# A change to a kernel

A Trainium2 kernel in Tile. Each change is traced through the code before it is run; then its result is given, and at the end why.

## The inputs

From the reference program:

~~~python
kernel_name = 'mk_seq_preln_d1_jaxref_r4_938cf9'
~~~

The reference program's inputs, by name, type and shape:

~~~text
L0_attn_hidden_states: float32 [8, 512, 512]
L0_attn_wq_a: float32 [384, 512]
L0_attn_q_norm_w: float32 [384]
L0_attn_wq_b: float32 [3072, 384]
L0_attn_wkv_a: float32 [192, 512]
L0_attn_kv_norm_w: float32 [128]
L0_attn_wkv_b: float32 [4096, 128]
L0_attn_wo: float32 [512, 2048]
L0_ffn_gate_w: float32 [512, 1536]
L0_ffn_up_w: float32 [512, 1536]
L0_ffn_down_w: float32 [1536, 512]
L0_ffn_gate_scale: float32 [1536]
L0_ffn_up_scale: float32 [1536]
L0_ffn_down_scale: float32 [512]
~~~

## The kernel

This version passes the check below.

~~~python
from collections import defaultdict
from contextlib import ExitStack
import concourse.bass as bass
import concourse.tile as tile
from concourse import mybir
from concourse.masks import make_identity
from concourse._compat import with_exitstack
F32 = mybir.dt.float32
F32R = mybir.dt.float32r
U32 = mybir.dt.uint32
AF = mybir.ActivationFunctionType
ALU = mybir.AluOpType
AX = mybir.AxisListType
PSUM = bass.MemoryType.PSUM
P = 128
B, S, H = 8, 512, 512
NT = S // P
NC = H // P
NH = 16
DN, DR, DV = 128, 64, 128
RQ, RKV = 384, 128
NR = RQ // P
G = 4
NG = NH // G
SCALE = float(1.0 / (DN + DR) ** 0.5)
EPS_RMS = 1e-6
EPS_LN = 1e-5
I = 1536
NI = I // P
Q = 32
NQ = P // Q
RL = RQ + RKV + DR
def round_e4m3fn(nc, out, w, pool):
    n = w.shape[1]
    m = pool.tile([P, n], F32, tag="tmp", name="q_m")
    nc.vector.tensor_scalar(
        m.bitcast(U32), w.bitcast(U32), 0x7F800000, None, ALU.bitwise_and
    )
    nc.vector.tensor_scalar(m, m, 2.0**-6, 1.5 * 2.0**20, ALU.max, ALU.mult)
    r = pool.tile([P, n], F32, tag="tmp", name="q_r")
    nc.gpsimd.tensor_tensor(r, w, m, ALU.add)
    nc.gpsimd.tensor_tensor(r, r, m, ALU.subtract)
    def rest():
        nc.vector.scalar_tensor_tensor(m, r, 2.0**128 / 464.0**2, r, ALU.mult, ALU.mult)
        nc.vector.scalar_tensor_tensor(out, m, 0.0, r, ALU.mult, ALU.add)
    return rest
class Layer:
    def __init__(self, ctx, tc, ins, out):
        self.tc, self.nc, self.ins, self.out = tc, tc.nc, ins, out
        nc = self.nc
        self.wp = ctx.enter_context(tc.tile_pool(name="w", bufs=1))
        self.xp = ctx.enter_context(tc.tile_pool(name="x", bufs=2))
        self.dram = dram = ctx.enter_context(tc.tile_pool(name="scratch", bufs=1, space=bass.MemoryType.DRAM))
        self.ident = self.wp.tile([P, P], F32, tag="ident", name="ident")
        make_identity(nc, self.ident)
        self.eps_ln = self.wp.tile([P, 1], F32, tag="eps_ln", name="eps_ln")
        nc.gpsimd.memset(self.eps_ln, EPS_LN)
        self.eps_rms = self.wp.tile([P, 1], F32, tag="eps_rms", name="eps_rms")
        nc.gpsimd.memset(self.eps_rms, EPS_RMS)
        self.x2 = [dram.tile([P, NT, H], F32, tag=f"x2_{b}", name=f"x2_{b}") for b in range(B)]
        self.ffn_w = {}
        self.scratch = {
            (w, i // n): dram.tile([P, n, H], F32R, tag=f"{w}d{i // n}", name=f"{w}d{i // n}")
            for w, n in (("wg", 3), ("wu", 4), ("wd", 4))
            for i in range(0, NI, n)
        }
        self.size = {"wg": 3, "wu": 4, "wd": 4}
    def load_w(self, name, src=None, pool=None, tag=None):
        src = self.ins[name] if src is None else src
        t = (pool or self.wp).tile(list(src.shape), F32, tag=tag or name, name=name)
        self.nc.sync.dma_start(t, src)
        return t
    def load_ffn(self, w, k, pool, tag):
        n = self.size[w]
        t = pool.tile([P, n, H], F32R, tag=tag, name=f"{w}{k}")
        self.nc.sync.dma_start(t.bitcast(F32), self.scratch[w, k].bitcast(F32))
        for j in range(n):
            self.ffn_w[w, k * n + j] = t[:, j, :]
    def ln_stats(self, x, small):
        nc = self.nc
        st = small.tile([P, NT, 6], F32, tag="ln_st", name="ln_st")
        mv = small.tile([P, NT, 2], F32, tag="ln_mv", name="ln_mv")
        for t in range(NT):
            nc.vector.bn_stats(st[:, t, :], x[:, t, :])
            nc.vector.bn_aggr(mv[:, t, :], st[:, t, :])
        sd = small.tile([P, NT], F32, tag="ln_sd", name="ln_sd")
        rstd = small.tile([P, NT], F32, tag="ln_rstd", name="ln_rstd")
        nc.scalar.activation(sd, mv[:, :, 1], AF.Sqrt, bias=self.eps_ln)
        nc.vector.reciprocal(rstd, sd)
        return mv, rstd
    def ln_apply(self, x, stats, t, work, bufs=None):
        mv, rstd = stats
        xn = work.tile([P, H], F32, tag="xn", name="xn", bufs=bufs)
        self.nc.vector.tensor_scalar(
            xn, x[:, t, :], mv[:, t, 0:1], rstd[:, t : t + 1], ALU.subtract, ALU.mult
        )
        return xn
    def ln_transposed(self, xn, psum):
        nc = self.nc
        pt = psum.tile([P, NC, P], F32, tag="t", name="ln_pt")
        for c in range(NC):
            nc.tensor.transpose(pt[:, c, :], xn[:, c * P : (c + 1) * P], self.ident)
        return pt
    def ffn_normed(self, x, small, work, psum, bufs=None):
        nc = self.nc
        yh = self.xp.tile([P, NC, S], F32R, tag="lat", name="yh")
        yl = self.wp.tile([P, NC, S], F32R, tag="tok", name="yl")
        got = {}
        def stats():
            got["ln"] = self.ln_stats(x, small)
        def apply(t):
            got[t] = self.ln_apply(x, got["ln"], t, work, bufs)
        def transpose(t):
            pt = self.ln_transposed(got.pop(t), psum)
            q = slice(t * P, (t + 1) * P)
            nc.scalar.copy(yh[:, :, q], pt)
            nc.vector.tensor_tensor(yl[:, :, q], pt, yh[:, :, q], ALU.subtract)
        return stats, apply, transpose, (yh, yl)
    def attention(self):
        tc, nc, ins, wp, xp = self.tc, self.nc, self.ins, self.wp, self.xp
        with ExitStack() as ctx:
            fp = ctx.enter_context(tc.tile_pool(name="a_f", bufs=2))
            hp = ctx.enter_context(tc.tile_pool(name="a_h", bufs=2))
            sp = ctx.enter_context(tc.tile_pool(name="a_s", bufs=4))
            ps_mm = ctx.enter_context(tc.tile_pool(name="ps_mm", bufs=2, space=PSUM))
            ps_sc = ctx.enter_context(tc.tile_pool(name="ps_sc", bufs=4, space=PSUM))
            ps_t = ctx.enter_context(tc.tile_pool(name="ps_t", bufs=1, space=PSUM))
            ps_av = ctx.enter_context(tc.tile_pool(name="ps_av", bufs=1, space=PSUM))
            def load_x(src):
                x = xp.tile([P, NT, H], F32, tag="x", name="x")
                for t in range(NT):
                    nc.sync.dma_start(x[:, t, :], src[:, t, :])
                return x
            def hidden(b):
                return ins["hid"][b].rearrange("(t p) h -> p t h", p=P)
            xs = {0: load_x(hidden(0))}
            wlr = self.load_w("wlr")
            qnw, knw, knr = self.load_w("qnw"), self.load_w("knw"), self.load_w("knr")
            nc.gpsimd.tensor_scalar(knr, knr, SCALE, None, ALU.mult)
            cs_s = None
            wqp_s, wa_s, wvo_s = [], [], []
            fold = {}
            def load_q(h):
                g, j = divmod(h, G)
                fold["q", h] = (
                    self.load_w("wqn", ins["wqn"][g][:, j], fp), self.load_w("wkn", ins["wkn"][g][:, j], fp)
                )
                if j == 0:
                    wqp_s.append(self.load_w(f"wqp{g}", ins["wqp"][g]))
            def load_o(h):
                g, j = divmod(h, G)
                fold["o", h] = (
                    self.load_w("wv", ins["wv"][g][:, j], fp), self.load_w("wo", ins["wo"][g][:, j], fp)
                )
            def fold_q(h):
                g, j = divmod(h, G)
                wqn, wkn = fold.pop(("q", h))
                if j == 0:
                    wa_s.append(wp.tile([P, G, NR, RKV], F32, tag=f"wa{g}", name=f"wa{g}"))
                    wqp = wqp_s[g]
                    for r in range(NR):
                        nc.gpsimd.tensor_scalar(
                            wqp[:, r, :], wqp[:, r, :], qnw[:, r : r + 1], None, ALU.mult
                        )
                ps = ps_mm.tile([P, NR, RKV], F32, tag="mm", name="wa_ps")
                for r in range(NR):
                    nc.tensor.matmul(
                        ps[:, r, :], wqn[:, r * P : (r + 1) * P], wkn, start=True, stop=True
                    )
                for r in range(NR):
                    nc.vector.scalar_tensor_tensor(
                        wa_s[g][:, j, r, :], ps[:, r, :], qnw[:, r : r + 1], knr, ALU.mult, ALU.mult
                    )
            def fold_o(h):
                g, j = divmod(h, G)
                wv, wo = fold.pop(("o", h))
                if j == 0:
                    wvo_s.append(wp.tile([P, G, H], F32, tag=f"wvo{g}", name=f"wvo{g}"))
                ps = ps_mm.tile([P, H], F32, tag="mm", name="wvo_ps")
                nc.tensor.matmul(ps, wv, wo, start=True, stop=True)
                nc.scalar.activation(wvo_s[g][:, j, :], ps, AF.Identity, scale=knw)
            def round_piece(w, i, half):
                n = self.size[w]
                cols = slice(half * H // 2, (half + 1) * H // 2)
                got = {}
                def load():
                    got["raw"] = fp.tile([P, H // 2], F32, tag="wo", name="raw")
                    nc.sync.dma_start(got["raw"], ins[w][i][:, cols])
                def first():
                    got["done"] = fp.tile([P, H // 2], F32R, tag="wo", name="done")
                    got["rest"] = round_e4m3fn(nc, got["done"], got["raw"], sp)
                def store():
                    nc.sync.dma_start(
                        self.scratch[w, i // n][:, i % n, cols].bitcast(F32), got["done"].bitcast(F32)
                    )
                return load, first, lambda: got["rest"](), store
            swap = [i ^ 1 for i in range(32)]
            def rope(pe, scale):
                out = sp.tile([P, S], F32, tag="tmp", name="roped")
                sw = sp.tile([P, S], F32, tag="tmp", name="rope_sw")
                own = sp.tile([P, S], F32, tag="tmp", name="rope_own")
                nc.vector.stream_shuffle(sw, pe, swap)
                nc.vector.scalar_tensor_tensor(own, pe, scale, cs_s[:, 0, :], ALU.mult, ALU.mult)
                nc.vector.scalar_tensor_tensor(sw, sw, scale, cs_s[:, 1, :], ALU.mult, ALU.mult)
                nc.gpsimd.tensor_tensor(out, own, sw, ALU.add)
                return out
            state = {}
            def latents(b):
                x = xs[b]
                lat = xp.tile([P, NR + 1, S], F32, tag="lat", name=f"lat_{b}")
                kvt = hp.tile([P, NT, RKV], F32, tag="kvt", name=f"kvt_{b}")
                kpe = hp.tile([P, 2, S], F32R, tag="kpe", name=f"kpe_{b}")
                tok = wp.tile([P, NT, RQ + 2 * DR], F32, tag="tok", name=f"tok_{b}")
                ss = sp.tile([P, 2, NT], F32, tag="ss", name="ss", bufs=1)
                rms = sp.tile([P, 2, NT], F32, tag="rms", name="rms", bufs=1)
                got = {}
                def stats():
                    got["ln"] = self.ln_stats(x, sp)
                def apply(t):
                    got[t] = self.ln_apply(x, got["ln"], t, hp, 1)
                def transpose_x(t):
                    pt = self.ln_transposed(got.pop(t), ps_t)
                    got["xT"] = hp.tile([P, NC, P], F32, tag="xT", name="xT", bufs=1)
                    nc.scalar.copy(got["xT"], pt)
                def project_x(t):
                    xT = got["xT"]
                    for k, (lo, hi, n) in enumerate(((0, RQ, RQ), (RQ, RL, RKV))):
                        ps = ps_mm.tile([P, hi - lo], F32, tag="mm", name="lr_ps")
                        for c in range(NC):
                            nc.tensor.matmul(
                                ps, xT[:, c, :], wlr[:, c, lo:hi], start=c == 0, stop=c == NC - 1
                            )
                        if k == 0:
                            nc.vector.tensor_copy(tok[:, t, :RQ], ps)
                        else:
                            nc.vector.tensor_copy(kvt[:, t, :], ps[:, :RKV])
                            for d in (RQ, RQ + DR):
                                nc.vector.tensor_copy(tok[:, t, d : d + DR], ps[:, RKV:])
                        nc.scalar.activation(
                            ps[:, :n], ps[:, :n], AF.Square, accum_out=ss[:, k, t : t + 1]
                        )
                def norms():
                    for k, n in enumerate((RQ, RKV)):
                        nc.scalar.activation(
                            rms[:, k, :], ss[:, k, :], AF.Sqrt, bias=self.eps_rms, scale=1.0 / n
                        )
                    nc.vector.reciprocal(rms, rms)
                def scale(t):
                    nc.vector.tensor_scalar(
                        tok[:, t, :RQ], tok[:, t, :RQ], rms[:, 0, t : t + 1], None, ALU.mult
                    )
                    nc.vector.tensor_scalar(
                        kvt[:, t, :], kvt[:, t, :], rms[:, 1, t : t + 1], None, ALU.mult
                    )
                def transpose_l(t):
                    pt = ps_t.tile([P, NR + 1, P], F32, tag="t", name="lat_pt")
                    for r in range(NR):
                        nc.tensor.transpose(pt[:, r, :], tok[:, t, r * P : (r + 1) * P], self.ident)
                    nc.tensor.transpose(pt[:, NR, :], kvt[:, t, :], self.ident)
                    nc.scalar.copy(lat[:, :, t * P : (t + 1) * P], pt)
                def rotary():
                    pt = ps_t.tile([P, NT, P], F32, tag="t", name="kpe_pt")
                    for t in range(NT):
                        nc.tensor.transpose(pt[:, t, :], tok[:, t, RQ:], self.ident)
                    r = rope(pt.rearrange("p t s -> p (t s)"), SCALE)
                    nc.scalar.copy(kpe[:, 0, :], r)
                    nc.gpsimd.tensor_tensor(kpe[:, 1, :], r, kpe[:, 0, :], ALU.subtract)
                call = lambda f, t: lambda: f(t)
                both = lambda f, g, t: lambda: (f(t), g(t + 1) if t + 1 < NT else None)
                work = [stats, call(apply, 0)]
                for t in range(NT):
                    work += [both(transpose_x, apply, t), call(project_x, t)]
                work += [norms, call(scale, 0)]
                work += [both(transpose_l, scale, t) for t in range(NT)]
                work += [rotary]
                return work, (lat, kvt, kpe)
            def project(b, h):
                lat = state["latents", b][0]
                g, j = divmod(h, G)
                rotated = None
                if h % 2 == 0:
                    pj = j // 2
                    ps = ps_mm.tile([P, S], F32, tag="mm", name="qpe_ps")
                    for r in range(NR):
                        nc.tensor.matmul(
                            ps, wqp_s[g][:, r, pj * P : (pj + 1) * P], lat[:, r, :], start=r == 0, stop=r == NR - 1
                        )
                    rotated = rope(ps, 1.0)
                ps = ps_mm.tile([P, S], F32, tag="mm", name="qn_ps")
                for r in range(NR):
                    nc.tensor.matmul(ps, wa_s[g][:, j, r, :], lat[:, r, :], start=r == 0, stop=r == NR - 1)
                qn = hp.tile([P, S], F32, tag="qn", name="qn")
                nc.scalar.copy(qn, ps)
                def parts():
                    if h % 2 == 0:
                        qpe = hp.tile([P, 2, S], F32R, tag="qpe", name="qpe")
                        for k in range(2):
                            own, other = slice(k * DR, (k + 1) * DR), slice((1 - k) * DR, (2 - k) * DR)
                            nc.scalar.copy(qpe[own, k, :], rotated[own])
                            nc.vector.tensor_tensor(
                                qpe[other, k, :], rotated[own], qpe[own, k, :], ALU.subtract
                            )
                        state["pair"] = qpe
                    state["head", b, h] = qn, state["pair"]
                return parts
            def scores(b, h, t, block):
                qn, qpe = state["head", b, h]
                lat, _, kpe = state["latents", b]
                q = slice(t * P, (t + 1) * P)
                sc = ps_sc.tile([P, S], F32, tag="sc", name="sc")
                nc.tensor.matmul(sc, qn[:, q], lat[:, NR, :], start=True, stop=False)
                for part in range(2):
                    nc.tensor.matmul(sc, qpe[:, h % 2, q], kpe[:, part, :], start=False, stop=part == 1)
                nmax = sp.tile([P, 1], F32, tag="nmax", name="nmax")
                nc.vector.tensor_reduce(nmax, sc, AX.X, ALU.max, negate=True)
                pr = hp.tile([P, S], F32, tag="pr", name="pr")
                den = sp.tile([P, 1], F32, tag="den", name="den")
                nc.scalar.activation(pr, sc, AF.Exp, bias=nmax, accum_out=den)
                def rest():
                    rden = sp.tile([P, 1], F32, tag="rden", name="rden")
                    nc.vector.reciprocal(rden, den)
                    nc.vector.tensor_scalar(pr, pr, rden, None, ALU.mult)
                    i = t % 2 * Q
                    nc.vector.transpose(
                        block[:, :, :, i : i + Q].rearrange("p c k i -> p k c i"),
                        pr.rearrange("p (k c j) -> p k c j", c=NQ, j=Q),
                    )
                return rest
            def transposed(block, prT, half):
                way = self.dram.tile([NQ, Q, NQ, NT * 2 * Q], F32, tag="way", name="way", bufs=4)
                nc.sync.dma_start(way.rearrange("a j c x -> (a j) c x"), block.rearrange("p c k i -> p c (k i)"))
                for c in range(NQ):
                    nc.sync.dma_start(
                        prT[c * Q : (c + 1) * Q, half].rearrange("j a k i -> j a (k i)"),
                        way[:, :, c].rearrange("a j x -> j a x"),
                    )
            def attend(b, h, prT):
                del state["head", b, h]
                kvt = state["latents", b][1]
                av = ps_av.tile([P, S], F32, tag="av", name="av")
                for kt in range(NT):
                    nc.tensor.matmul(av, kvt[:, kt, :], prT[:, :, :, kt, :], start=kt == 0, stop=kt == NT - 1)
                o = hp.tile([P, S], F32, tag="o", name="o", bufs=5)
                nc.scalar.copy(
                    o.rearrange("p (u t a i) -> p u t a i", u=2, t=2, i=Q),
                    av.rearrange("p (u a t i) -> p u t a i", u=2, t=2, i=Q),
                )
                state["o", b, h] = o
            def output(b, g):
                x = xs[b]
                o = [state.pop(("o", b, g * G + j)) for j in range(G)]
                def tile(t):
                    ps = ps_mm.tile([P, H], F32, tag="mm", name="wo_ps")
                    for j in range(G):
                        nc.tensor.matmul(
                            ps, o[j][:, t * P : (t + 1) * P], wvo_s[g][:, j, :], start=j == 0, stop=j == G - 1
                        )
                    nc.vector.tensor_tensor(x[:, t, :], x[:, t, :], ps, ALU.add)
                def store():
                    if g == NG - 1:
                        nc.sync.dma_start(self.x2[b], x)
                return [lambda t=t: tile(t) for t in range(NT)] + [store]
            later = defaultdict(list)
            steps = [(b, h, t) for b in range(B) for h in range(NH) for t in range(NT)]
            at = {step: i for i, step in enumerate(steps)}
            work, state["latents", 0] = latents(0)
            for f in work[:-1]:
                f()
            load_q(0)
            fold_q(0)
            cs_s = self.load_w("cs")
            work[-1]()
            project(0, 0)()
            load_q(1)
            fold_q(1)
            load_q(2)
            for h in range(NH):
                if h + 2 < NH:
                    later[at[0, h, 0]].append(lambda h=h: fold_q(h + 2))
                if h + 3 < NH:
                    later[at[0, h, 1]].append(lambda h=h: load_q(h + 3))
                later[at[0, h, 0]].append(lambda h=h: load_o(h))
                later[at[0, h, 3]].append(lambda h=h: fold_o(h))
            todo = [(w, i) for i in range(NI) for w in ("wg", "wu")] + [("wd", i) for i in range(NI)]
            for k, (w, i, half) in enumerate((w, i, half) for w, i in todo for half in range(2)):
                b, n = divmod(k, 12)
                i0 = at[b + 1, n + 2, 3]
                for d, f in zip((-2, 0, 1, 3), round_piece(w, i, half)):
                    later[i0 + d].append(f)
            def prepare(b):
                xs[b] = load_x(hidden(b))
                work, made = latents(b)
                state["latents", b] = made
                i = at[b - 1, 4, 0]
                for f in work:
                    later[i].append(f)
                    i += 2
                assert i < at[b - 1, NH - 1, 0]
            def prepare_ffn():
                self.fx = load_x(self.x2[0])
                stats, apply, transpose, self.y = self.ffn_normed(self.fx, sp, hp, ps_t, 1)
                i = at[B - 1, 4, 0]
                later[i].append(stats)
                for t in range(NT):
                    later[i + 2 + 4 * t].append(lambda t=t: apply(t))
                    later[i + 4 + 4 * t].append(lambda t=t: transpose(t))
                for g in range(NG):
                    later[at[B - 1, G * g + 3, 1]].append(
                        lambda g=g: self.load_ffn("wg", g, wp, f"wa{g}")
                    )
                for g in range(NG - 1):
                    later[at[B - 1, G * g + 7, 0]].append(
                        lambda g=g: self.load_ffn("wu", g, wp, f"wvo{g}")
                    )
            for b in range(1, B):
                later[at[b - 1, 2, 0]].append(lambda b=b: prepare(b))
            later[at[B - 1, 2, 0]].append(prepare_ffn)
            prT = block = None
            for i, (b, h, t) in enumerate(steps):
                if t == 0:
                    prT = hp.tile([P, 2, NQ, NT, 2 * Q], F32, tag="prT", name="prT")
                if t % 2 == 0:
                    block = hp.tile([P, NQ, NT, 2 * Q], F32, tag="block", name="block")
                later[i + 1].insert(0, scores(b, h, t, block))
                if t % 2 == 1:
                    later[i + 1].insert(1, lambda block=block, prT=prT, t=t: transposed(block, prT, t // 2))
                if t == NT - 1:
                    later[i + 5].append(lambda b=b, h=h, prT=prT: attend(b, h, prT))
                    if h % G == G - 1:
                        later[i + 6].append(
                            lambda b=b, g=h // G, i=i: [
                                later[i + n].append(f) for n, f in zip((7, 8, 11, 12, 13), output(b, g))
                            ]
                        )
                if t == 1 and i + NT - 1 < len(steps):
                    later[i].append(
                        lambda i=i: later[i + 1].append(project(*steps[i + NT - 1][:2]))
                    )
                for f in later.pop(i, ()):
                    f()
            while later:
                for f in later.pop(min(later)):
                    f()
            self.load_ffn("wd", 0, wp, f"wvo{NG - 1}")
    def ffn(self):
        tc, nc, ins, xp = self.tc, self.nc, self.ins, self.xp
        with ExitStack() as ctx:
            wp = ctx.enter_context(tc.tile_pool(name="f_w", bufs=1))
            qp = ctx.enter_context(tc.tile_pool(name="f_q", bufs=2))
            ps_g = ctx.enter_context(tc.tile_pool(name="ps_g", bufs=2, space=PSUM))
            ps_u = ctx.enter_context(tc.tile_pool(name="ps_u", bufs=2, space=PSUM))
            ps_d = ctx.enter_context(tc.tile_pool(name="ps_d", bufs=2, space=PSUM))
            ps_t = ctx.enter_context(tc.tile_pool(name="ps_ft", bufs=2, space=PSUM))
            gs, us, ds = (self.load_w(k, pool=wp) for k in ("gs", "us", "ds"))
            for k in range(1, NI // 4):
                self.load_ffn("wd", k, wp, f"wd{k}")
            w = self.ffn_w
            x, y = self.fx, self.y
            for b in range(B):
                x_next = None
                if b + 1 < B:
                    x_next = xp.tile([P, NT, H], F32, tag="x", name="fx")
                    nc.sync.dma_start(x_next, self.x2[b + 1])
                    stats, apply, transpose, y_next = self.ffn_normed(x_next, qp, qp, ps_t)
                fh = wp.tile([P, NI, S], F32R, tag="fh", name="fh")
                fl = wp.tile([P, NI, S], F32R, tag="fl", name="fl")
                for i in range(NI):
                    pg = ps_g.tile([P, S], F32, tag="g", name="pg")
                    pu = ps_u.tile([P, S], F32, tag="u", name="pu")
                    for ps, name in ((pg, "wg"), (pu, "wu")):
                        for c in range(NC):
                            for k in range(2):
                                nc.tensor.matmul(
                                    ps,
                                    w[name, i][:, c * P : (c + 1) * P],
                                    y[k][:, c, :],
                                    start=c == 0 and k == 0,
                                    stop=c == NC - 1 and k == 1,
                                )
                    gate = qp.tile([P, S], F32, tag="gate", name="gate")
                    nc.scalar.activation(gate, pg, AF.Silu, scale=gs[:, i : i + 1])
                    fuse = qp.tile([P, S], F32, tag="fuse", name="fuse")
                    nc.vector.scalar_tensor_tensor(
                        fuse, pu, us[:, i : i + 1], gate, ALU.mult, ALU.mult
                    )
                    nc.scalar.copy(fh[:, i, :], fuse)
                    nc.gpsimd.tensor_tensor(fl[:, i, :], fuse, fh[:, i, :], ALU.subtract)
                    if b + 1 < B and i == 4:
                        stats()
                    if b + 1 < B and i in (6, 8):
                        apply(i // 2 - 3)
                for t in range(NT):
                    pd = ps_d.tile([P, H], F32, tag="d", name="pd")
                    for i in range(NI):
                        for f in (fh, fl):
                            nc.tensor.matmul(
                                pd,
                                f[:, i, t * P : (t + 1) * P],
                                w["wd", i],
                                start=i == 0 and f is fh,
                                stop=i == NI - 1 and f is fl,
                            )
                    if b + 1 < B and t < 2:
                        for k in (2 * t, 2 * t + 1):
                            transpose(k)
                            if t == 0:
                                apply(k + 2)
                    o = qp.tile([P, H], F32, tag="out", name="o")
                    nc.vector.tensor_tensor(o, pd, ds, ALU.mult)
                    nc.gpsimd.tensor_tensor(o, o, x[:, t, :], ALU.add)
                    nc.sync.dma_start(self.out[b, t * P : (t + 1) * P, :], o)
                if b + 1 < B:
                    x, y = x_next, y_next
@with_exitstack
def layer(ctx, tc, out, **ins):
    it = Layer(ctx, tc, ins, out)
    it.attention()
    it.ffn()
def kernel(**inputs):
    import numpy as np
    import concourse.bacc as bacc
    from concourse.bass_utils import run_bass_kernel_spmd
    a = {k.split("_", 1)[1]: np.asarray(v) for k, v in inputs.items()}
    def rows(w):
        return w.reshape(-1, P, w.shape[1]).transpose(1, 0, 2)
    wq = a["attn_wq_b"].T.reshape(RQ, NG, G, DN + DR)
    wkv = a["attn_wkv_b"].T.reshape(RKV, NG, G, DN + DV)
    inv = 1.0 / 10000.0 ** (np.arange(0, DR, 2, dtype=np.float32) / DR)
    f = np.outer(np.arange(S, dtype=np.float32), inv).T
    sin = np.sin(f)
    cos = np.tile(np.repeat(np.cos(f), 2, axis=0), (2, 1))
    sin = np.tile(np.stack([-sin, sin], axis=1).reshape(DR, S), (2, 1))
    arrays = {
        "hid": a["attn_hidden_states"],
        "wlr": rows(np.concatenate([a["attn_wq_a"].T, a["attn_wkv_a"].T], axis=1)),
        "qnw": a["attn_q_norm_w"].reshape(NR, P).T,
        "knw": a["attn_kv_norm_w"].reshape(1, P).T,
        "knr": np.broadcast_to(a["attn_kv_norm_w"], (P, P)),
        "wqn": wq[..., :DN].transpose(1, 3, 2, 0),
        "wqp": np.stack([rows(wq[:, g, :, DN:].reshape(RQ, G * DR)) for g in range(NG)]),
        "wkn": wkv[..., :DN].transpose(1, 3, 2, 0),
        "wv": wkv[..., DN:].transpose(1, 3, 2, 0),
        "wo": np.stack([rows(w) for w in a["attn_wo"].T.reshape(NG, G * DV, H)]),
        "cs": np.stack([cos, sin], axis=1).astype(np.float32),
        "wg": a["ffn_gate_w"].reshape(NC, P, NI, P).transpose(2, 1, 0, 3).reshape(NI, P, H),
        "wu": a["ffn_up_w"].reshape(NC, P, NI, P).transpose(2, 1, 0, 3).reshape(NI, P, H),
        "wd": a["ffn_down_w"].reshape(NI, P, H),
        "gs": a["ffn_gate_scale"].reshape(NI, P).T,
        "us": a["ffn_up_scale"].reshape(NI, P).T,
        "ds": np.broadcast_to(a["ffn_down_scale"], (P, H)),
    }
    arrays = {f"in_{k}": np.ascontiguousarray(v) for k, v in arrays.items()}
    nc = bacc.Bacc("TRN2", target_bir_lowering=False, num_devices=1)
    ins = {
        k.removeprefix("in_"): nc.dram_tensor(k, v.shape, mybir.dt.from_np(v.dtype), kind="ExternalInput").ap()
        for k, v in arrays.items()
    }
    out = nc.dram_tensor("out", (B, S, H), F32, kind="ExternalOutput").ap()
    with tile.TileContext(nc) as tc:
        layer(tc, out, **ins)
    r = run_bass_kernel_spmd(nc, [arrays], core_ids=[0])
    return r.results[0]["out"]
~~~

## The check

Each version is built for the chip and then run in the instruction-level simulator with its race detector on. The run must end, and the outputs must be finite and agree with the reference within bounds. A version can fail by a data race, a semaphore race, a deadlock, NaN or inf, wrong values, a read of memory that it has not written, or a refusal by the build. The simulator fills memory that was never written with NaN and refuses most reads of bytes that still belong to an earlier tile. Tile gives a tile its slot at its first write; tiles of one tag take their slots in the order in which the code first writes them, while other ready work may be reordered; a deadlock over slots is found when the kernel is built. The race detector takes semaphore waits and drains, with what follows from them, as order. Queue order serves between TensorE's matmuls and transposes, except in the row-tile case below; on another engine it does not order a compute instruction's write after an earlier compute instruction's read, whatever the distance. It also counts as data races, when nothing orders them, two engines on one PSUM bank and 32-partition quadrant, reads included; two matmuls from different row tiles of one tiling mode into one bank and quadrant; and two Pool instructions in which different Q7 cores both read or both write the same 16 partitions, the cores being counted from each operand's start partition. A wait on an engine's compute instruction covers its earlier compute instructions. Most reads of SBUF or PSUM bytes last written under another tensor's name are refused, padding included.

## Change 1, to the kernel above

~~~diff
--- before.py
+++ after.py
@@ -415,32 +415,33 @@
             for b in range(1, B):
                 later[at[b - 1, 2, 0]].append(lambda b=b: prepare(b))
             later[at[B - 1, 2, 0]].append(prepare_ffn)
-            prT = block = None
-            for i, (b, h, t) in enumerate(steps):
-                if t == 0:
-                    prT = hp.tile([P, 2, NQ, NT, 2 * Q], F32, tag="prT", name="prT")
-                if t % 2 == 0:
-                    block = hp.tile([P, NQ, NT, 2 * Q], F32, tag="block", name="block")
-                later[i + 1].insert(0, scores(b, h, t, block))
-                if t % 2 == 1:
-                    later[i + 1].insert(1, lambda block=block, prT=prT, t=t: transposed(block, prT, t // 2))
-                if t == NT - 1:
-                    later[i + 5].append(lambda b=b, h=h, prT=prT: attend(b, h, prT))
-                    if h % G == G - 1:
-                        later[i + 6].append(
-                            lambda b=b, g=h // G, i=i: [
-                                later[i + n].append(f) for n, f in zip((7, 8, 11, 12, 13), output(b, g))
-                            ]
+            with tc.manual_schedule():
+                prT = block = None
+                for i, (b, h, t) in enumerate(steps):
+                    if t == 0:
+                        prT = hp.tile([P, 2, NQ, NT, 2 * Q], F32, tag="prT", name="prT")
+                    if t % 2 == 0:
+                        block = hp.tile([P, NQ, NT, 2 * Q], F32, tag="block", name="block")
+                    later[i + 1].insert(0, scores(b, h, t, block))
+                    if t % 2 == 1:
+                        later[i + 1].insert(1, lambda block=block, prT=prT, t=t: transposed(block, prT, t // 2))
+                    if t == NT - 1:
+                        later[i + 5].append(lambda b=b, h=h, prT=prT: attend(b, h, prT))
+                        if h % G == G - 1:
+                            later[i + 6].append(
+                                lambda b=b, g=h // G, i=i: [
+                                    later[i + n].append(f) for n, f in zip((7, 8, 11, 12, 13), output(b, g))
+                                ]
+                            )
+                    if t == 1 and i + NT - 1 < len(steps):
+                        later[i].append(
+                            lambda i=i: later[i + 1].append(project(*steps[i + NT - 1][:2]))
                         )
-                if t == 1 and i + NT - 1 < len(steps):
-                    later[i].append(
-                        lambda i=i: later[i + 1].append(project(*steps[i + NT - 1][:2]))
-                    )
-                for f in later.pop(i, ()):
-                    f()
-            while later:
-                for f in later.pop(min(later)):
-                    f()
+                    for f in later.pop(i, ()):
+                        f()
+                while later:
+                    for f in later.pop(min(later)):
+                        f()
             self.load_ffn("wd", 0, wp, f"wvo{NG - 1}")
     def ffn(self):
         tc, nc, ins, xp = self.tc, self.nc, self.ins, self.xp
~~~

### Trace

1. The diff, hunk by hunk.
   - One hunk in `attention()`. It wraps `prT = block = None`, the `for i, (b, h, t) in enumerate(steps)` loop and the `while later` drain in `with tc.manual_schedule():`.
   - The bodies are only indented. No shape, tag, `bufs`, index or engine changes.
   - `self.load_ffn("wd", 0, wp, ...)` stays outside, as do the prologue (`work[:-1]`, `fold_q(0)`, `project(0, 0)()`) and `ffn()`.
   - Touched indirectly is every tile first written in the main loop: PSUM tags `mm`, `sc`, `t`, `av`; SBUF tags `x`, `lat`, `tok`, `kvt`, `kpe`, `tmp`, `wo`, `wqn`, `wkn`, `wv`, `pr`, `block`, `prT`, `qn`, `qpe`, `o`, `wa{g}`, `wvo{g}`; DRAM tag `way`.

2. What the new context means. The body of `manual_schedule` is not printed. By its name, instructions traced inside keep the written order instead of being picked by readiness. The order in which the closures run then becomes the issue order. The slot question for each tag is therefore: in written order, does the last access of the old holder come before the first write of the tile that takes its slot? Outside the block, ready work could be moved ahead of a blocked write.

3. PSUM tags. `sc` (4 slots) is written by three matmuls, then read by `tensor_reduce` and `activation` in the same `scores` call. `mm` (2) is consumed inside `project`, `tile(t)`, `fold_q`, `fold_o` and `project_x`. `t` (1) is copied out inside each transpose helper; in `rotary`, `rope` reads `pt` before returning. `av` (1) is copied to `o` inside `attend`. These close in written order.

4. `pr`, 2 slots. `scores` at step i writes pr_i. Its `rest` sits at position 0 of `later[i + 1]`. At step i+1, `scores` runs first and writes pr_{i+1}, then `rest` of i runs. Two are live, and pr_{i+2} comes after that `rest`. Closes.

5. `block` and `prT`, 2 slots each. A block's last read is `transposed`, one step after its odd t; the next block but one comes later. prT of head h is read by `attend` at i+5, with i = at[h,3], so at [h+2,0]. prT of h+2 is first written by `transposed` at [h+2,2]. Closes.

6. `tmp`, 4 slots. `first` runs at t=3 and leaves m and r live until `rest` at the next t=0. `rope` in `project` runs at t=1, and its `out` is last read by `parts` at t=2. `rotary` is work item 17, offset 32 steps from [b-1,4,0], so [b-1,12,0]. The rounding `rest` for that step was appended at setup and so stands earlier in the list. At most 4 live. Closes.

7. `wo` in `fp`, 2 slots. `raw` is loaded at i0-2 and last read at i0; `done` is written at i0+1 and stored at i0+3. The next `raw` is loaded at i0+2 beside the live `done`, which makes two. The next `done` comes at i0+5. Closes. The first `raw` is at [1,2,1], after `fold_o(15)` at [0,15,3].

8. `o`, 5 slots. With i = at[4g+3,3], the group's four tiles are read until i+12. `attend` of 4g+4 runs at i+9 (fifth slot) and of 4g+5 at i+13. Closes exactly.

9. `wa{g}` and `wvo{g}`, 1 slot. `project(7, 4g+3)` is called at [4g+2,1]; the `wg` load is at [4g+3,1]. The last `tile(t)` of group g is at i+12; the `wu` load is at [4g+7,0] = i+13. Closes.

10. `x` in `xp`, 2 slots. Is x_{b-2} finished when `prepare(b)` loads x_b?
   - b=1: `prepare(1)` at [0,2,0], step 8, takes the second slot beside x_0. Closes.
   - b=2: `later[at[b - 1, 2, 0]]` gives [1,2,0] = 64+8 = step 72. `prepare` immediately runs `xs[b] = load_x(hidden(b))`, whose `nc.sync.dma_start(x[:, t, :], ...)` is the first write of x_2. Slots hold x_0 and x_1.
   - x_0's last users: `output(0, 3)`. The trigger is step i = at[0,15,3] = 63. At `later[i + 6]` = 69, the functions go to i+7, i+8, i+11, i+12, i+13 = 70, 71, 74, 75, 76.
   - Steps 74 and 75 still run `nc.vector.tensor_tensor(x[:, t, :], x[:, t, :], ps, ALU.add)` for t=2 and 3 on x_0, and step 76 runs `nc.sync.dma_start(self.x2[b], x)`.
   So the load at 72 needs a slot whose holder is read and written until 76.

11. Could x_2 take the other slot? x_1 is the residual of batch 1, which is running; `output(1, *)` still adds into it. No.

12. Would it be enough that only each engine's queue keeps its order? The DVE adds at 74 and 75 are on another engine and could proceed. The store at 76 is on `nc.sync`, the same queue as the load at 72. The load waits for x_0's release, the release waits for the store, and the store stands behind the load. `transposed` traffic on the sync queue for head 2 of batch 1 stands behind it too. The cycle exists under either reading of a kept order. In the free schedule the store may be moved ahead of the blocked load, which is how the passing version gets through.

13. The pattern recurs for b = 3 to 7, and in `prepare_ffn` at [7,2,0], where `self.fx` needs the slot of x_6, stored at [7,3,0].

14. Remaining tags. `lat_2` is first written by `transpose_l` late in batch 1, after lat_0's last reader. `kvt_2` is first written after [1,4,0]; `attend(0,15)` ran at step 68. `kpe`, `tok`, `qn`, `qpe`, `xn` and `xT` also release before reuse. No new read without a writer appears, and dependencies are still tracked, so no race or stale data arises from order alone.

15. Weighing. One certain fault under written order: tag `x` at step 72 waits on step 76, on the same queue. Slot deadlocks are found when the kernel is built. The open point is the unprinted behaviour of `manual_schedule`; if it only hinted at order, the kernel would pass. The forecast is a deadlock over the slots of `x`.

Verdict before the run: it deadlocks (chance of passing: 10 in 100).

### Result

The version deadlocked.

~~~text
DeadlockException: Deadlock detected!
Tile x_2475 (needed by I-2476, InstDMACopy from kernel.py::132) is waiting for a slot of tag 'x' (without tag= or offset=, a tile's tag is its name) of pool 'x' (bufs=2); all of that tag's slots are held by x_111, x_579.
Tile qn_ps_2623 (needed by I-2624, InstMatmult from kernel.py::291) is waiting for a slot of tag 'mm' of pool 'ps_mm' (bufs=2); all of that tag's slots are held by qpe_ps_2612, wo_ps_2560.
If the tiles on a line above must be live at the same time, raise bufs= for their tag or give some of them another tag.
  line 560, in kernel: with tile.TileContext(nc) as tc:
~~~

## Trying a fix

Step 10 found this: x_2475 is batch 2's load at 72; x_111 is stored at 76. Step 12's free adds are not: `raw`, loaded at 73, queues behind it, so `first` at 75 likely holds wo_ps_2560 and qpe_ps_2612. Loads, including `prepare_ffn`'s, must follow the store.

~~~diff
--- before.py
+++ after.py
@@ -406,5 +406,5 @@
                     later[i + 4 + 4 * t].append(lambda t=t: transpose(t))
                 for g in range(NG):
-                    later[at[B - 1, G * g + 3, 1]].append(
+                    later[at[B - 1, G * g + 3, 2]].append(
                         lambda g=g: self.load_ffn("wg", g, wp, f"wa{g}")
                     )
@@ -414,6 +414,6 @@
                     )
             for b in range(1, B):
-                later[at[b - 1, 2, 0]].append(lambda b=b: prepare(b))
-            later[at[B - 1, 2, 0]].append(prepare_ffn)
+                later[at[b - 1, 3, 1]].append(lambda b=b: prepare(b))
+            later[at[B - 1, 3, 1]].append(prepare_ffn)
             with tc.manual_schedule():
                 prT = block = None
~~~

Step 77 follows the store at 76; step 76 itself would not do, since `prepare` would stand before the store in its list. `stats` still starts at 80. The `wg` loads move one step so that `prepare_ffn` does not append to the list already popped. Other tags close in written order, with `tmp` and `wo` exactly full. The risk is a further hidden wait or an effect of the unprinted `manual_schedule`. Chance of passing: 84 in 100.

The patched version passed the check.

The run confirms that loading after the store ends the wait; the patched version was not run on a chip. The patch cures the fault and keeps `manual_schedule`; for batch 2, the load precedes `stats` by 3 steps, not 8. The `prepare_ffn` and `wg` lines were not tested alone. "Step 12's free adds are not" is wrong for step 74's add. "`tmp` and `wo` exactly full" holds for `wo`; `tmp` peaks at 3 of 4.

## Why change 1 failed

Under a kept written order, a tile's first write is safe when it comes after the last use of the tile whose slot it takes. Otherwise the write waits on that use, and the build deadlocks if the use in turn stands behind the write, directly on its own queue or through another engine. That the order is kept is read from the name `manual_schedule` and from the results. Free ordering presumably protected these lines before the change, by moving the store ahead of the blocked load.

On a chip. The build stops while the instructions are being ordered, so no program exists and nothing reaches a chip.

The trace in hindsight. Steps 10 and 12 decided it: the slot still in use, and the cycle on the sync queue.

One statement in step 12 is false: "The DVE adds at 74 and 75 are on another engine and could proceed". The add at 74 could. The one at 75 stands behind `first` on VectorE, which waits for a `raw` load queued behind `x`. Step 1's list of tags is also incomplete: it leaves out `xn`, `xT`, `wqp{g}` and the small statistics tiles, among others; the failure does not turn on them.

Steps 2 and 12 rested on the unprinted body of `manual_schedule`, read from its name. The deadlock bears that reading out for each engine's own queue: TensorE had come to `qn_ps_2623`, at step 77, while the load of step 72 stood blocked. That the free schedule moves the store ahead (step 12) is inferred. The failing build did not single out step 13's later batches; the patched version moves their loads too, and no run tested those moves alone.

To carry over. When a change fixes a written order that the scheduler was free to alter, compare for each tag the step of the new tile's first write with the step of the old holder's last use. Where the write comes first, see whether that use can go on without it, and follow what else queues behind the blocked write on the same engine.
